# A change to a kernel

A Trainium2 kernel in raw Bass. Each change is traced through the code before it is run; then its result is given, and at the end why.

## The inputs

From the reference program:

~~~python
kernel_name = 'mk_flamingo_gated_d1_seqx_r4_4e4fe0'
~~~

The reference program's inputs, by name, type and shape:

~~~text
x: float32 [2, 1024, 256]
ctx_768: float32 [2, 64, 192]
g_xattn: float32 [1]
g_ffn: float32 [1]
L0_xattn_g_x: float32 [256]
L0_xattn_b_x: float32 [256]
L0_xattn_g_c: float32 [192]
L0_xattn_b_c: float32 [192]
L0_xattn_Wq: float32 [256, 1024]
L0_xattn_Wk: float32 [192, 1024]
L0_xattn_Wv: float32 [192, 1024]
L0_xattn_Wo: float32 [1024, 256]
L0_ffn_router_w: float32 [256, 8]
L0_ffn_router_b: float32 [8]
L0_ffn_w1: float32 [8, 256, 512]
L0_ffn_b1: float32 [8, 512]
L0_ffn_w2: float32 [8, 512, 256]
L0_ffn_b2: float32 [8, 256]
L0_ffn_sw1: float32 [2, 256, 512]
L0_ffn_sb1: float32 [2, 512]
L0_ffn_sw2: float32 [2, 512, 256]
L0_ffn_sb2: float32 [2, 256]
~~~

## The kernel

This version passes the check below. Parts that the changes do not touch are left out, as marked.

~~~python
import numpy as np
import concourse.bass as bass
from concourse import mybir
from contextlib import ExitStack
F32 = mybir.dt.float32
F32R = mybir.dt.float32r
I32 = mybir.dt.int32
U32 = mybir.dt.uint32
ALU = mybir.AluOpType
ACT = mybir.ActivationFunctionType
AX = mybir.AxisListType
P = 128
BATCH, SEQ, D = 2, 1024, 256
TOK = BATCH * SEQ
NT = TOK // P
# ... lines 16 to 20 left out
KC, CK = 2, CDIM // 2
E, S, HID = 8, 2, 512
HC = HID // P
SHC = S * HC
TOPK = 2
DOUBLES = (TOK * TOPK // P - E) // 2
SINGLES = E
MIXED = E // 2
HALF = P // 2
SLOT_TILES = SINGLES + 2 * DOUBLES
SINGLE_SLOTS = SINGLES + MIXED
PAIR_SLOTS = slice(SINGLE_SLOTS, SINGLE_SLOTS + 2 * DOUBLES)
HALF_SLOTS = slice(PAIR_SLOTS.stop, PAIR_SLOTS.stop + 2 * MIXED)
SLOTS = HALF_SLOTS.stop
assert 2 * (SINGLE_SLOTS + 2 * DOUBLES) >= TOK * TOPK // HALF + E - 1
DOUBLE0 = 6
SINGLE1 = DOUBLE0 + 2 * DOUBLES
SUB = 256
TPS = SUB // P
NSUB = TOK // SUB
EARLY = 6
PAIRS = SHC // 2
BANK = 512
INNER = H * DH
EPS = 1e-5
SCALE = 1.0 / np.sqrt(DH)
BIAS_ROWS = E + S
GROUPS = ((0, 2), (2, 4), (4, 8), (8, NT))
# ... lines 49 to 53 left out
NAME_TILES = (E - 1) * NT + TOK * TOPK // P + E - 1
NAME = 3
IN_FLIGHT = 4
TABLE_BATCHES = (0, 1, 2, 3, 4, 12, SLOT_TILES)
COPIES = 3
GAP = 32
BLOCKS = P // GAP
def build(nc, x, ctx, g_xattn, g_ffn, g_x, b_x, g_c, b_c, Wq, Wk, Wv, Wo,
          router_w, router_b, w1, b1, w2, b2, sw1, sb1, sw2, sb2, out):
    st = ExitStack()
    with st:
        def sb(name, shape, dt=F32):
            return st.enter_context(nc.sbuf_tensor(name, shape, dt))
# ... lines 67 to 75 left out
        y_tok = nc.dram_tensor("y_tok", [TOPK * TOK + NAME_TILES * P, D], F32, kind="Internal").ap()
        HT_WORDS, W_WORDS, SW_WORDS = SHC * SUB, E * HC * D, S * KD * HID
        AT_X = 0
        AT_COLS = AT_X + NT * D
        AT_Y = AT_COLS + 2 * KD * SUB
        AT_YT = AT_Y + 2 * KC * INNER
        AT_W = AT_YT + KD * TOK
# ... lines 83 to 86 left out
        AT_W2_HI = AT_YT + EARLY * KD * SUB - W_WORDS
        assert AT_W2_HI >= AT_COLS
        ALIGN = 32
        origin = -(-nc.sbuf_base // ALIGN) * ALIGN
        sb("mapped", [P, END])
# ... lines 92 to 97 left out
        assert NAME_TILES * NAME <= 2 * KD * SUB
        yT = at_words("yT", [P, NT, KD, P], AT_YT)
# ... lines 100 to 104 left out
        w2_raw = at_words("w2_raw", [P, E, HC, D], AT_W2)
        w2_s = split("w2", [P, E, HC, D], AT_W2_HI, AT_W2)
# ... lines 107 to 110 left out
        w2_mixed = at_words("w2_mixed", [P, 2, HC, D], AT_SW + 2 * KD * HID)
        assert 2 * KD * HID + 2 * HC * D == 2 * SW_WORDS
        AT_LATE_Y = AT_YT + EARLY * KD * SUB
# ... lines 114 to 118 left out
        assert HID + 2 * D <= (NSUB - EARLY) * KD * SUB and AT_W2_HI + W_WORDS <= AT_LATE_Y
        sw1_s = [v[:, 0:SW_WORDS].rearrange("p (s k n) -> p s k n", s=S, k=KD) for v in sw_s]
        sw2_s = [v[:, SW_WORDS:].rearrange("p (m n) -> p m n", m=SHC) for v in sw_s]
        wk_sb = at_words("wk_sb", [P, KC, INNER], AT_Y)
        wv_sb = at_words("wv_sb", [P, KC, INNER], AT_Y + KC * INNER)
        wq_sb = at_words("wq_sb", [P, KD, INNER], AT_YT)
        wo_sb = at_words("wo_sb", [P, NPAIR, D], AT_YT + KD * INNER)
        b2_split = at_words("b2_split", [COPIES * GAP, D], AT_Y, F32R)
        def row_of(word, specs):
            got = []
            for name, shape, dt in specs:
                got.append(at_words(name, shape, word, dt))
                word += int(np.prod(shape[1:]))
                word = -(-word // 8) * 8
            return got, word
        (ctx_sb, cn, cnT, kT, wqT), end = row_of(AT_W + 2 * A_WORDS, [
            ("ctx_sb", [P, CDIM], F32), ("cn", [P, CDIM], F32), ("cnT", [P, KC, P], F32),
            ("kT", [P, NPAIR, BATCH * CTX], F32), ("wqT", [P, NPAIR, KD, P], F32)])
        assert end <= AT_W + 4 * A_WORDS
        (Eb0, Eb1, half_sum, zbuf, xn_raw, xn_hi, xn_lo, pt_hi, pt_lo, ybuf, yTb, vbd), scratch = row_of(AT_STEP, [
            ("Eb0", [P, H, CTX], F32), ("Eb1", [P, H, CTX], F32), ("half_sum", [P, H, CTX // 2], F32),
            ("zbuf", [P, 2, D], F32), ("xn_raw", [P, 2, KD, P], F32), ("xn_hi", [P, 2, KD, P], F32R),
            ("xn_lo", [P, 2, KD, P], F32R), ("pt_hi", [P, NPAIR, P], F32R), ("pt_lo", [P, NPAIR, P], F32R),
            ("ybuf", [P, 2, D], F32), ("yTb", [P, 2, KD, P], F32), ("vbd", [P, NPAIR, BATCH, P], F32)])
        Eb = (Eb0, Eb1)
# ... lines 144 to 172 stand in the diff
            return (split(name + "_cols", [P, TPS, KD, P], cols_at, cols_at + KD * SUB),
                    at_words(name + "_stage", [P, 2, 2, SUB], stage_at),
                    split(name + "_hT", [P, SHC, SUB], stage_at + 4 * SUB, stage_at + 4 * SUB + HT_WORDS))
        early = shared_buffers("early", AT_COLS, AT_STEP)
        SUB_WORDS = 2 * KD * SUB + 4 * SUB + 2 * HT_WORDS
# ... lines 178 to 180 left out
        assert 2 * NT * D <= W_WORDS and SUB_WORDS + 2 * KD * SUB <= W_WORDS
        assert 4 * SUB + 2 * HT_WORDS <= W_WORDS
        (hs, hr, xsl, xsT_hi, xsT_lo, ysl, hr_hi, hr_lo, xsT2_lo), end = row_of(AT_STEP, [
            ("hs", [P, HID], F32), ("hr", [P, HC, P], F32), ("xsl", [P, 2, D], F32),
            ("xsT_hi", [P, KD, P], F32R), ("xsT_lo", [P, KD, P], F32R), ("ysl", [P, 2, D], F32),
            ("hr_hi", [P, 2, HC, P], F32R), ("hr_lo", [P, 2, HC, P], F32R), ("xsT2_lo", [P, KD, 2 * P], F32R)])
        AT_HS, AT_HR = AT_STEP, AT_STEP + HID
        AT_XST = AT_HR + HC * P + 2 * D
        AT_HR_HI = AT_XST + 2 * KD * P + 2 * D
        xsl2 = at_words("xsl2", [P, 2, D], AT_HS)
        xsl3 = at_words("xsl3", [P, 2, D], AT_HR_HI + 4 * HC * P)
        hr2 = at_words("hr2", [P, 2, 2 * P], AT_HR)
        xsT2_hi = at_words("xsT2_hi", [P, KD, 2 * P], AT_XST, F32R)
        hr2_hi = at_words("hr2_hi", [P, HC, 2 * P], AT_HR_HI, F32R)
        hr2_lo = at_words("hr2_lo", [P, HC, 2 * P], AT_HR_HI + 2 * HC * P, F32R)
        PAIR_WORDS = 2 * SUB
        assert 2 * D == PAIR_WORDS and 2 * KD * P == PAIR_WORDS and HID + HC * P == 4 * SUB
        assert end <= AT_W2
        ident = sb("ident", [P, P])
        vec_col, cvec_col = sb("vec_col", [P, NVEC]), sb("cvec_col", [CK, NCVEC])
# ... lines 201 to 203 left out
        b1_col = vec_col[:, NVEC - E * HC:]
        b1_cur = sb("b1_cur", [P, 2, HC])
        rw_sb = sb("rw_sb", [P, KD, E])
        rb_bc = sb("rb_bc", [P, E])
        bias_rows = sb("bias_rows", [P, D], F32R)
        gate = sb("gate", [P, 2])
        tg = sb("tg", [P, 2])
        half_tg = sb("half_tg", [P, 1])
        minus_half = sb("minus_half", [P, NT])
        eps_col, warm = sb("eps_col", [P, 1]), sb("warm", [P, 1])
        stc, mvc, vec, rc = sb("stc", [P, 6]), sb("mvc", [P, 2]), sb("vec", [P, 1]), sb("rc", [P, 1])
        st2, mv2, ve2, r2 = sb("st2", [P, 2, 6]), sb("mv2", [P, 2, 2]), sb("ve2", [P, 2]), sb("r2", [P, 2])
        pos = sb("pos", [P, TOPK, NT], I32)
        emap = sb("emap", [P, SLOTS], I32)
        name_tile = sb("name_tile", [P, SLOTS], I32)
        named = sb("named", [P, TOPK, NT, NAME])
        table = sb("table", [P, SLOT_TILES, NAME])
        table_mixed = sb("table_mixed", [P, MIXED, NAME])
        comb = sb("comb", [P, NT, BIAS_ROWS])
        comb_s = sb("comb_s", [P, 2, TPS, GAP], F32R)
        comb_t = sb("comb_t", [P, 2, TPS * GAP])
        block_of = sb("block_of", [P, BLOCKS])
        bias_w = sb("bias_w", [P, 2, SUB], F32R)
        ld_ctx, ld_cvec, ld_v, ld_o, ld_small, ld_late, rows_moved = (
            sem(n) for n in ("ld_ctx", "ld_cvec", "ld_v", "ld_o", "ld_small", "ld_late", "rows_moved"))
# ... lines 229 to 234 left out
        LATE_LOADS = 2 + 2 + 2 + 2 * COPIES
# ... lines 236 to 261 left out
        tables_ready, rank_read, runs_ready = sem("tables_ready"), sem("rank_read"), sem("runs_ready")
        route, chosen_ready, count_psum, dif_ready, ex_ready, pos_ready, routed_all = (
            sem(n) for n in ("route", "chosen_ready", "count_psum", "dif_ready", "ex_ready", "pos_ready", "routed_all"))
# ... lines 265 to 270 left out
        NAMES_MADE = 5 + 2 * TOPK
        ROWS_CLEARED, NO_NAMES_MADE, VBD_CLEARED = NAMES_MADE + 2, NAMES_MADE + 5, NAMES_MADE + 6
        table_loaded = [sem(f"table_loaded{i}") for i in range(len(TABLE_BATCHES) - 1)]
# ... lines 274 to 299 left out
        def peeled(t):
            return isinstance(t, int)
# ... lines 302 to 322 left out
        def attention(eng, step, before={}):
# ... lines 324 to 336 left out
        SPLIT = 2
# ... lines 338 to 344 left out
        DELAY = 3
# ... lines 346 to 367 left out
        def routed(eng, step, double, before={}):
# ... lines 369 to 381 left out
        assert LAST == EARLY + 1
        ACC, LAST_ACC = 6, 2
        GROUPS_OUT = (3, 0, 1, 2)
        assert EARLY * TPS == 3 * GROUP_OUT
        def group(g):
            return slice(g * GROUP_OUT, (g + 1) * GROUP_OUT)
        def tiles_before(s, par):
            return (s // 2) * 16 if peeled(s) else (s - par) * 8
        @block.sync
        def _(sp):
# ... lines 392 to 417 left out
            for n in range(COPIES):
                sp.dma_start(b2_rows[n * GAP:n * GAP + E, :], b2).then_inc(ld_late, 16)
                sp.dma_start(b2_rows[n * GAP + E:n * GAP + BIAS_ROWS, :], sb2).then_inc(ld_late, 16)
            sp.wait_ge(counters, NO_NAMES_MADE)
            sp.dma_start(names.rearrange("(p j) c -> p j c", p=P), no_names[:, :, :]).then_inc(names_filled, 16)
            def move_rows():
                sp.wait_ge(b2_ready, 2)
                sp.wait_ge(counters, ROWS_CLEARED)
                for b in range(BLOCKS):
                    for n in range(COPIES):
                        first = b * GAP + n * BIAS_ROWS
                        sp.dma_start(bias_rows[first:first + BIAS_ROWS, :].bitcast(F32),
                                     b2_split[n * GAP:n * GAP + BIAS_ROWS, :].bitcast(F32)).then_inc(rows_moved, 16)
# ... lines 431 to 443 left out
            sp.wait_ge(routed_all, 1)
            sp.wait_ge(pos_ready, TOPK * len(RANKED))
# ... lines 446 to 453 left out
            def experts_of(m):
                for a in range(2):
                    sp.load(expert_regs[a], emap[0:1, at(HALF_SLOTS.start + 2 * m + a)])
                return [sp.snap(r, min_val=0, max_val=E - 1) for r in expert_regs]
            def load_mixed_names(m):
                for a in range(2):
                    sp.load(half_regs[a], name_tile[0:1, at(HALF_SLOTS.start + 2 * m + a)])
# ... lines 461 to 483 left out
                                 ).then_inc(w2m_loaded, 16)
            def bring_back(part, lo, done):
                kept, home = (sw_lo_kept, sw_s[1]) if lo else (sw_hi_kept, sw_s[0])
                piece = slice(part * SW_WORDS, (part + 1) * SW_WORDS)
                sp.dma_start(home[:, piece].bitcast(F32), kept[:, piece]).then_inc(done, 16)
# ... lines 489 to 495 stand in the diff
                sp.load(regs[n], name_tile[0:1, entry(s):entry(s) + 1])
                row = sp.snap(regs[n], min_val=0, max_val=NAME_TILES - 1)
                sp.dma_start(table[:, s, :], name_tiles[at(row)].rearrange("a p c -> p (a c)")
                             ).then_inc(table_loaded[batch_of(s)[0]], 16)
            for m in range(MIXED):
                load_mixed_first(m)
                load_mixed_second(m)
            sp.wait_ge(pe_mixed, (MIXED - 1) * 4 + GIVEN)
            bring_back(0, False, sw1_back)
            sp.wait_ge(ym_stored, 16 * MIXED)
# ... lines 506 to 513 left out
            sp.wait_ge(ym_stored, 16 * MIXED)
            for g in GROUPS_OUT:
                for i in range(TOPK):
# ... lines 517 to 529 left out
        def _(pool):
# ... lines 531 to 539 left out
            nc.gpsimd.tensor_scalar(vec[:, :], mvc[:, 1:2], EPS, None, ALU.add).then_inc(crc_ready, 1)
# ... lines 541 to 547 left out
            nc.gpsimd.iota(iota_slot_i[:, HALF_SLOTS], [[-2, MIXED], [1, 2]], base=2 * MIXED - 2, channel_multiplier=0
                           ).then_inc(counters, 1)
            for k in range(TOPK):
# ... lines 551 to 558 left out
            nc.gpsimd.iota(no_names[:, :, 1:2].bitcast(I32), [[1, NAME_TILES], [1, 1]], base=TOPK * TOK,
                           channel_multiplier=NAME_TILES).then_inc(counters, 1)
            def twice_first(n_group):
                first, end = GROUPS[n_group]
                g, n = slice(first, end), n_group * 6
                pool.wait_ge(mv1_ready, end)
                nc.gpsimd.tensor_scalar(ve1[:, g], mv1[:, g, 1], EPS, None, ALU.add).then_inc(r1_step, 1)
                pool.wait_ge(r1_step, n + 1)
                nc.gpsimd.tensor_tensor(ra[:, g], ve1[:, g], minus_half[:, g], ALU.pow).then_inc(r1_step, 1)
                pool.wait_ge(r1_step, n + 2)
                nc.gpsimd.tensor_tensor(rq[:, g], ra[:, g], ra[:, g], ALU.mult).then_inc(r1_step, 1)
            def twice_last(n_group):
                first, end = GROUPS[n_group]
                g, n = slice(first, end), n_group * 6
                pool.wait_ge(r1_step, n + 3)
                nc.gpsimd.tensor_tensor(rq[:, g], rq[:, g], mv1[:, g, 1], ALU.mult).then_inc(r1_step, 1)
                pool.wait_ge(r1_step, n + 4)
                nc.gpsimd.tensor_scalar(rq[:, g], rq[:, g], EPS, None, ALU.add).then_inc(r1_step, 1)
                pool.wait_ge(r1_step, n + 5)
                nc.gpsimd.tensor_tensor(rb[:, g], rq[:, g], minus_half[:, g], ALU.pow).then_inc(r1_step, 1)
                pool.wait_ge(r1_step, n + 6)
                nc.gpsimd.tensor_tensor(r1[:, g], ra[:, g], rb[:, g], ALU.mult).then_inc(r1_ready, 1)
# ... lines 581 to 588 left out
            def step(i, par, has, fixed, turn=False):
                q = 1 - par
                def scale_rows():
                    if has(i - 1):
                        pool.wait_ge(mv2_ready, i)
                        nc.gpsimd.tensor_tensor(ve2[:, q:q + 1], mv2[:, q, 1:2], eps_col[:, :], ALU.add).then_inc(r2_ready, 1)
# ... lines 595 to 597 left out
                def halves():
                    if has(i + 1):
# ... lines 600 to 602 left out
                        nc.gpsimd.tensor_tensor(half_sum[:, :, :], Eb[q][:, :, 0:CTX // 2], Eb[q][:, :, CTX // 2:], ALU.add
# ... lines 604 to 612 left out
                def normalise():
                    if has(i + 1):
                        pool.wait_ge(rcp_ready, i + 2)
                        for g in range(2):
                            heads = slice(g * H // 2, (g + 1) * H // 2)
                            nc.gpsimd.tensor_tensor(Eb[q][:, heads, :], Eb[q][:, heads, :],
                                                    rinv[:, q, heads].unsqueeze(2).broadcast_to([P, H // 2, CTX]), ALU.mult
# ... lines 620 to 643 left out
            turns = [(n, k, t) for n in range(len(RANKED)) for k in range(TOPK) for t in range(NT)[RANKED[n]]]
            def name(first, end):
                for n, k, t in turns[first:end]:
                    pool.wait_ge(pos_ready, n * TOPK + k + 1)
# ... lines 648 to 658 left out
            def gather(s):
# ... lines 660 to 664 left out
                d = (s - DOUBLE0) // 2
# ... lines 666 to 681 left out
            def gather_mixed(m):
                pool.wait_ge(tm_loaded, 32 * MIXED)
                if m:
                    pool.wait_ge(pe_mixed, (m - 1) * 4 + TURNED)
                else:
                    pool.wait_ge(late_kept, 32)
                nc.gpsimd.indirect_dma_start(rows_mixed[:, :], None, y_rows,
                                             bass.IndirectOffsetOnAxis(ap=table_mixed[:, m, 0:1].bitcast(I32), axis=0)
                                             ).then_inc(rm_loaded, 16)
            def scatter_mixed(m):
                pool.wait_ge(act_mixed, m * 3 + ACT_OUT)
                nc.gpsimd.indirect_dma_start(y_tok, bass.IndirectOffsetOnAxis(ap=table_mixed[:, m, 1:2].bitcast(I32), axis=0),
                                             y_mixed[:, :], None).then_inc(ym_stored, 16)
# ... lines 695 to 698 left out
            for s in range(DOUBLE0):
                if s + 2 < DOUBLE0:
                    gather(s + 2)
                if s >= DOUBLE0 - 2:
                    gather(s + 4)
                if s >= 3:
# ... lines 705 to 724 stand in the diff
                    if d + 3 == DOUBLES:
                        gather(SINGLE1 + n)
                if d % 2 and (d + 1) // 2 < MIXED:
                    gather_mixed((d + 1) // 2)
            for s in range(SINGLE1 + 1, SLOT_TILES):
# ... lines 730 to 735 left out
        def _(act):
# ... lines 737 to 740 left out
            for v, n in ((sb1.rearrange("s (m p) -> (s m) p", p=P), SHC), (g_x.rearrange("(k p) -> k p", p=P), KD),
                         (b_x.rearrange("(k p) -> k p", p=P), KD), (b1.rearrange("e (m p) -> (e m) p", p=P), E * HC)):
# ... lines 743 to 790 left out
            def step(i, par, has, fixed, turn=False):
# ... lines 792 to 823 left out
                if has(i - 3):
                    act.wait_ge(idx_ready, i - 2)
                    nc.scalar.activation(val[:, at(i - 3), :].rearrange("p a k -> p (a k)"), v8[:, q, 0:TOPK], ACT.Copy
                                         ).then_inc(top_kept, 1)
                    nc.scalar.activation(idx[:, at(i - 3), :].rearrange("p a k -> p (a k)"), i8[:, q, 0:TOPK], ACT.Copy
# ... lines 829 to 846 left out
            def w1_copy(e):
                if e == 0:
                    act.wait_ge(ld_w1, 16)
                nc.scalar.activation(w1_s[0][:, e, :, :], w1_raw[:, e, :, :], ACT.Copy).then_inc(w1_hi_ready, 1)
            W2_FREE = {1: 0, 2: 0, 3: 0, 4: 0, 5: 2, 6: 4, 7: 6, 0: 6}
# ... lines 852 to 857 stand in the diff
            def activations(j, buffers):
                _, stage, _ = buffers
                for u in range(2):
                    last = nc.scalar.activation(stage[:, j % 2, u, :], bank[2 + j][:, u * SUB:(u + 1) * SUB], ACT.Gelu,
                                                bias=sb1_col[:, 2 * j + u:2 * j + u + 1])
# ... lines 863 to 867 left out
            def shared(c, buffers, pairs=range(PAIRS), copies=(), ahead=None):
                for j in pairs:
# ... lines 870 to 872 left out
                    if not (peeled(c) and (c in (0, LAST) and j < 2)):
# ... lines 874 to 892 left out
            def exponent(n):
                act.wait_ge(dif_ready, n + 1)
                nc.scalar.activation(ex[:, RANKED[n]], dif[:, RANKED[n]], ACT.Exp).then_inc(ex_ready, 1)
# ... lines 896 to 910 left out
            def copies(c):
                return ([lambda e=e: w1_copy(e) for e in W1_HI.get(c, ())]
                        + [lambda e=e: w2_copy(e) for e in W2_HI.get(c, ())])
# ... lines 914 to 920 left out
            def output(s, par):
                act.wait_ge(ye_psum, s + 1)
                if not peeled(s) or s >= 2:
# ... lines 924 to 930 left out
            def step(s, par):
                if s + 1 == DOUBLE0:
# ... lines 933 to 945 left out
                act.wait_ge(ht_psum, s + 1 if s < DOUBLE0 else s + 1 - 2 * DOUBLES)
# ... lines 947 to 949 left out
                for m in range(HC):
# ... lines 951 to 957 left out
            def double(d, par, s, j, u=None):
# ... lines 959 to 965 left out
                def kept(h):
                    act.wait_ge(ht_raw, s + (h + 1))
                    if d == 0:
                        act.wait_ge(ye_psum, DOUBLE0 - 1 + h)
                    elif h == 0:
                        act.wait_ge(half_used, s - DOUBLE0)
# ... lines 972 to 1015 left out
        def _(pe):
# ... lines 1017 to 1306 left out
            pe.wait_ge(rows_moved, BLOCKS * COPIES * 16)
# ... lines 1308 to 1310 left out
            def turn(s, par):
                pe.wait_ge(xsl_loaded[par], 16 * (s // 2 + 1) if s < DOUBLE0 else 16 * (s // 2 + 1) - 16 * (DOUBLES // 2))
# ... lines 1313 to 1379 left out
            def step(s, par):
# ... lines 1381 to 1411 left out
                pe.wait_ge(h_ready, s + 1 if s < DOUBLE0 else s + 1 - 2 * DOUBLES)
# ... lines 1413 to 1417 left out
            def double(d, par, s, j, u=None):
                pe.wait_ge(xt_lo, s + 2)
                if d == 0:
                    pe.wait_ge(h_ready, DOUBLE0)
                else:
                    pe.wait_ge(ht_raw, s - 2)
                pe.wait_ge(w1_moved, s + (2 - DOUBLE0))
                for m in range(HC):
                    if m == HC // 2 and u == 0:
                        pe.wait_ge(act_mixed, j * 3 + ACT_FREE)
                    if m == HC // 2 and d == DOUBLES - 3:
                        pe.wait_ge(act_mixed, MIXED * 3 + ACT_FREE)
# ... lines 1430 to 1512 left out
        def _(dve):
# ... lines 1514 to 1523 left out
            def rank_tables():
# ... lines 1525 to 1528 left out
                nc.vector.tensor_scalar(cnT[0:CK, 1, :], bank[CN_BANKS[1]][0:CK, 0:P], gc_col[:, 1:2], bc_col[:, 1:2],
                                        ALU.mult, ALU.add).then_inc(cnt_ready, 1)
# ... lines 1531 to 1534 left out
                nc.vector.tensor_copy(iota_e[:, :], iota_e_i[:, :]).then_inc(tables_ready, 1)
                nc.vector.tensor_copy(iota_tile[:, :], iota_tile_i[:, :]).then_inc(tables_ready, 1)
                nc.vector.tensor_copy(iota_slot[:, :], iota_slot_i[:, :]).then_inc(tables_ready, 1)
                dve.wait_ge(tables_ready, TABLES - 1)
                nc.vector.tensor_scalar(first_row[:, :], iota_e[:, :], float(TOK), None, ALU.mult).then_inc(tables_ready, 1)
# ... lines 1540 to 1546 left out
            def moments(first, end):
                for t in range(first, end):
                    dve.wait_ge(st1_ready, t + 1)
                    nc.vector.bn_aggr(mv1[:, t, :], st1[:, t, :]).then_inc(mv1_ready, 1)
# ... lines 1551 to 1585 left out
            def step(i, par, has, fixed, turn=False):
# ... lines 1587 to 1597 left out
                def maximum():
                    if has(i + 2):
                        alone()
                        dve.wait_ge(s_psum, i + 3)
                        nc.vector.tensor_reduce(mx[:, par, :], scores, AX.X, ALU.max).then_inc(max_ready, 1)
# ... lines 1603 to 1645 left out
                if has(i + 1):
                    alone()
                    dve.wait_ge(half_ready, i + 2)
                    nc.vector.tensor_reduce(sm[:, q, :], half_sum[:, :, :], AX.X, ALU.add).then_inc(sum_ready, 1)
                    dve.wait_ge(sum_ready, i + 2)
                    nc.vector.reciprocal(rinv[:, q, :], sm[:, q, :]).then_inc(rcp_ready, 1)
# ... lines 1652 to 1658 left out
                if has(i - 2):
# ... lines 1660 to 1662 left out
                    nc.vector.tensor_tensor(lg[:, par, :], bank[0][:, 0:E], rb_bc[:, :], ALU.add).then_inc(l_ready, 1)
                    alone()
                    dve.wait_ge(l_ready, i - 1)
                    nc.vector.max(v8[:, par, :], lg[:, par, :]).then_inc(val_ready, 1)
# ... lines 1667 to 1675 left out
                if has(i - 2):
                    alone()
                    dve.wait_ge(val_ready, i - 1)
                    nc.vector.max_index(i8[:, par, :], v8[:, par, :], lg[:, par, :]).then_inc(idx_ready, 1)
            dve.wait_ge(r1_ready, 1)
            count = [0]
            def link(ins):
                count[0] += 1
                ins.then_inc(route, 1)
                dve.wait_ge(route, count[0])
# ... lines 1686 to 1696 left out
            def choose(n):
# ... lines 1698 to 1701 left out
                nc.vector.tensor_tensor(dif[:, g], val[:, g, 1], val[:, g, 0], ALU.subtract).then_inc(dif_ready, 1)
# ... lines 1703 to 1705 left out
                nc.vector.tensor_tensor(chosen[:, g, :], oh[:, 0, g, :], oh[:, 1, g, :], ALU.add).then_inc(chosen_ready, 1)
# ... lines 1707 to 1716 left out
            def read_counts(n, ahead, totals):
# ... lines 1718 to 1723 left out
                nc.vector.tensor_tensor(place[:, g, :], ahead, tot[:, g, :], ALU.subtract).then_inc(rank_read, 1)
            def rank(n):
# ... lines 1726 to 1732 left out
                while d < RANK_TILES:
                    link(nc.vector.tensor_tensor(runs[1 - a][:, PADT:, :], runs[a][:, PADT:, :],
                                                 runs[a][:, PADT - d:PADT + RANK_TILES - d, :], ALU.add))
                    a, d = 1 - a, 2 * d
                assert a == 1
                dve.wait_ge(rank_read, n + 1)
                link(nc.vector.tensor_tensor(place[:, g, :], place[:, g, :], runs[a][:, PADT:, :], ALU.add))
            def position(n, k):
                g = RANKED[n]
                link(nc.vector.tensor_tensor(picked[:, k, g, :], oh[:, k, g, :], place[:, g, :], ALU.mult))
                link(nc.vector.tensor_reduce(pos_f[:, k, g], picked[:, k, g, :], AX.X, ALU.add))
                nc.vector.tensor_copy(pos[:, k, g], pos_f[:, k, g]).then_inc(pos_ready, 1)
# ... lines 1745 to 1752 left out
            def bias_weights(c, *later):
                tiles = [comb[:, bass.ds(b * TPS, TPS), :] for b in (c, *later)]
                for n, part in enumerate(tiles):
                    halves = comb_s[:, n, :, 0:COPIES * BIAS_ROWS].rearrange("p t (n e) -> p t n e", n=COPIES)
                    last = nc.vector.tensor_copy(halves[:, :, 0::2, :], part.unsqueeze(2).broadcast_to([P, TPS, 2, BIAS_ROWS]))
# ... lines 1758 to 1768 left out
                for n in range(1 + len(later)):
                    last = nc.vector.tensor_tensor(
                        bias_w[:, n, :].rearrange("p (t b j) -> p t b j", t=TPS, b=BLOCKS),
                        comb_t[:, n, :].rearrange("p (t j) -> p t j", t=TPS).unsqueeze(2).broadcast_to([P, TPS, BLOCKS, GAP]),
                        block_of[:, :].unsqueeze(1).unsqueeze(3).broadcast_to([P, TPS, BLOCKS, GAP]), ALU.mult)
                last.then_inc(cur_ready, 1)
            def add_shared(c, t, done):
                dve.wait_ge(acc_psum, c * TPS + (t + 1))
                row = xs_all[:, at(c * TPS + t), :].rearrange("p a d -> p (a d)")
                nc.vector.scalar_tensor_tensor(row, bank[6 + t][:, 0:D], half_tg[:, 0:1], row, ALU.mult, ALU.add
                                               ).then_inc(done, 1)
            def add_later(c):
                dve.wait_ge(bias_psum, c - DELAY + 1)
                for t in range(TPS):
                    row = xs_all[:, at((c - DELAY) * TPS + t), :].rearrange("p a d -> p (a d)")
                    nc.vector.scalar_tensor_tensor(row, bank[1][:, t * D:(t + 1) * D], half_tg[:, 0:1], row, ALU.mult,
                                                   ALU.add)
# ... lines 1786 to 1799 left out
            for counted, tiles in ((upto, any_e), (upto_half[:, :], tiles_e)):
                if tiles is tiles_e:
                    link(nc.vector.tensor_scalar(upto_half[:, :], upto, -float(HALF), None, ALU.add))
                link(nc.vector.tensor_tensor(full_tile[:, :, :], counted.unsqueeze(2).broadcast_to([P, E, NT]),
                                             iota_tile[:, :].unsqueeze(1).broadcast_to([P, E, NT]), ALU.is_gt))
                link(nc.vector.tensor_reduce(tiles[:, :], full_tile[:, :, :], AX.X, ALU.add))
            hidden_rest(1, 1, early)
            for k in range(TOPK):
                link(nc.vector.tensor_tensor(ohp[:, k, :, :], oh[:, k, :, :],
                                             prob[:, k, :].unsqueeze(2).broadcast_to([P, NT, E]), ALU.mult))
            link(nc.vector.tensor_tensor(place[:, :, :], ohp[:, 0, :, :], ohp[:, 1, :, :], ALU.add))
            link(nc.vector.memset(comb[:, :, :], 1.0))
            link(nc.vector.tensor_scalar(comb[:, :, 0:E], place[:, :, :], float(S), None, ALU.mult))
# ... lines 1813 to 1815 left out
            link(nc.vector.tensor_copy(run_e[0][:, 0, PADE:], tiles_e[:, :]))
            link(nc.vector.tensor_reduce(run_e[0][:, 1, PADE:], full_tile[:, :, 1::2], AX.X, ALU.add))
            link(nc.vector.tensor_tensor(run_e[0][:, 2, PADE:], any_e[:, :], tiles_e[:, :], ALU.subtract))
            f, d = 0, 1
            while d < E:
                link(nc.vector.tensor_tensor(run_e[1 - f][:, :, PADE:], run_e[f][:, :, PADE:],
                                             run_e[f][:, :, PADE - d:PADE + E - d], ALU.add))
                f, d = 1 - f, 2 * d
            ends, pairs, odd_halves = (run_e[f][:, n, PADE:] for n in range(3))
            in_pairs = run_e[1 - f][:, 1, :]
            link(nc.vector.tensor_scalar(in_pairs[:, PADE:], pairs, float(DOUBLES), 2.0, ALU.min, ALU.mult))
            link(nc.vector.tensor_tensor(ends_s[:, :], ends, in_pairs[:, PADE:], ALU.subtract))
            link(nc.vector.tensor_tensor(two_u[:, :], in_pairs[:, PADE:], in_pairs[:, PADE - 1:PADE + E - 1], ALU.subtract))
            link(nc.vector.tensor_scalar(unused[:, 1, :], two_u[:, :], -1.0, float(NT), ALU.mult, ALU.add))
            link(nc.vector.tensor_scalar(unused[:, 0, :], tiles_e[:, :], -1.0, float(NT), ALU.mult, ALU.add))
            link(nc.vector.tensor_tensor(unused[:, 0, 0:E - 1], unused[:, 0, 0:E - 1], two_u[:, 1:E], ALU.add))
            whole = slice(0, PAIR_SLOTS.stop)
            parts = ((slice(0, SINGLE_SLOTS), ends_s[:, 0:E - 1]), (PAIR_SLOTS, in_pairs[:, PADE:PADE + E - 1]))
            for part, stops in parts:
                size = part.stop - part.start
                link(nc.vector.tensor_tensor(passed[:, part, :], iota_slot[:, part].unsqueeze(2).broadcast_to([P, size, E - 1]),
                                             stops.unsqueeze(1).broadcast_to([P, size, E - 1]), ALU.is_ge))
            link(nc.vector.tensor_reduce(emap_f[:, whole], passed[:, whole, :], AX.X, ALU.add))
            for n, (part, _) in enumerate(parts):
                size = part.stop - part.start
                link(nc.vector.tensor_tensor(passed[:, part, :], passed[:, part, :],
                                             unused[:, n, 0:E - 1].unsqueeze(1).broadcast_to([P, size, E - 1]), ALU.mult))
# ... lines 1843 to 1859 stand in the diff
                link(nc.vector.tensor_scalar(spilt[:, :], moved_f[:, over], 2.0, None, ALU.mult))
                link(nc.vector.tensor_tensor(change[:, 0, :, :], spilt[:, :].unsqueeze(2).broadcast_to(shape),
                                             iota_e[:, 0:2].unsqueeze(1).broadcast_to(shape), ALU.add))
            def blend(n, all_slots, whole_tiles):
                of_halves = all_slots[:, HALF_SLOTS].rearrange("p (m a) -> p m a", a=2)
                link(nc.vector.tensor_tensor(change[:, n, :, :], whole_tiles, of_halves, ALU.subtract))
                link(nc.vector.tensor_tensor(change[:, n, :, :], change[:, n, :, :],
                                             spills[:, :].unsqueeze(2).broadcast_to(shape), ALU.mult))
                link(nc.vector.tensor_tensor(of_halves, of_halves, change[:, n, :, :], ALU.add))
# ... lines 1869 to 1877 stand in the diff
                dve.wait_ge(w2_hi_ready, W2_SPLIT.index(e) + 1)
                nc.vector.tensor_tensor(w2_s[1][:, e, :, :], w2_raw[:, e, :, :], w2_s[0][:, e, :, :].bitcast(F32),
                                        ALU.subtract).then_inc(w2_ready, 1)
            def w1_rest(e):
                dve.wait_ge(w1_hi_ready, e + 1)
                nc.vector.tensor_tensor(w1_s[1][:, e, :, :], w1_raw[:, e, :, :], w1_s[0][:, e, :, :].bitcast(F32),
                                        ALU.subtract).then_inc(w1_ready, 1)
            def hidden_rests(c, buffers, with_later=False, rests=(), ahead=None):
                for j in range(PAIRS):
# ... lines 1887 to 1896 stand in the diff
                    add_later(c)
            def rests(c):
                return ([lambda e=e: w1_rest(e) for e in W1_LO.get(c, ())]
                        + [lambda e=e: w2_rest(e) for e in W2_LO.get(c, ())])
            def add_step(c):
                for t in range(TPS):
                    add_shared(c, t, acc_free)
            hidden_rests(SPLIT, early, rests=rests(SPLIT), ahead=SPLIT + 1)
            for c in range(DELAY, DELAY + len(LATER)):
# ... lines 1906 to 1921 left out
            def bias_of(n, par):
                return nc.vector.tensor_copy(b1_cur[:, par, :], b1_col[:, bass.ds(expert(n) * HC, HC)])
# ... lines 1924 to 1933 left out
            def step(s, par):
                if s != SINGLE1:
                    bias_and_hidden(s, par)
                if s + 1 < SLOT_TILES:
                    fetch(s + 1, entry(s + 1))
                    if s + 1 == DOUBLE0:
# ... lines 1940 to 1944 left out
                if s == DOUBLE0 - 3:
# ... lines 1946 to 1951 left out
                if s == DOUBLE0 - 2:
                    fetch(3, entry(tile_of(1)))
                    move_weights(1, 0)
                if s == DOUBLE0 - 1:
# ... lines 1956 to 1958 left out
            def double(d, par, s, j, u=None):
# ... lines 1960 to 1963 left out
                if d == 0:
                    hidden_left(DOUBLE0 - 1, 1)
# ... lines 1966 to 1970 left out
                if more:
                    fetch(2 + par, s + (4 + SINGLE_SLOTS - DOUBLE0))
# ... lines 1973 to 1988 left out
            def mixed_hidden(m):
                dve.wait_ge(w2m_loaded, m * 64 + 64)
                dve.wait_ge(pe_mixed, m * 4 + HIDDEN)
                nc.vector.tensor_tensor(h_mixed[:, :], bank[HM_BANK][:, :], h_mixed[:, :], ALU.add).then_inc(hm_ready, 1)
# ... lines 1993 to 2001 left out
            def add_got(n):
                g = GROUPS_OUT[n]
                dve.wait_ge(got[g], 16 * TOPK)
                nc.vector.tensor_tensor(y_got[0][:, group(g), :], y_got[0][:, group(g), :], y_got[1][:, group(g), :],
                                        ALU.add).then_inc(summed, 1)
                dve.wait_ge(summed, 2 * n + 1)
                nc.vector.tensor_tensor(xs_all[:, group(g), :], xs_all[:, group(g), :], y_got[0][:, group(g), :],
                                        ALU.add).then_inc(summed, 1)
            def add_last(c, acc):
                for t in range(TPS):
                    dve.wait_ge(acc_psum, c * TPS + (t + 1))
                    nc.vector.scalar_tensor_tensor(xs_all[:, c * TPS + t, :], bank[acc + t][:, 0:D], half_tg[:, 0:1],
                                                   xs_all[:, c * TPS + t, :], ALU.mult, ALU.add).then_inc(out_ready, 1)
# ... lines 2015 to 2041 left out
~~~

## The check

Each version is built for the chip and then run in the instruction-level simulator with its race detector on. The run must end, and the outputs must be finite and agree with the reference within bounds. A version can fail by a data race, a semaphore race, a deadlock, NaN or inf, wrong values, a read of memory that it has not written, or a refusal by the build. The simulator fills memory that was never written with NaN and refuses most reads of bytes that still belong to an earlier tile.

## Change 1, to the kernel above

~~~diff
--- before.py
+++ after.py
@@ -144,29 +144,36 @@
         NVEC, NCVEC = SHC + 2 * KD + E * HC, 2 * KC
         PADT, PADE = RANK_TILES // 2, E // 2
         (vec_rows, cvec_rows, b2_rows, st1, ones, before, iota_e_i, iota_tile_i, iota_slot_i,
-         iota_e, iota_tile, iota_slot, oh, chosen, run_a0, run_a1, run_b0, run_b1, run_e0, run_e1, full_tile, tiles_e, any_e, upto_half, tot, place, picked, pos_f, passed,
-         emap_f, first_row, unused, two_u, ends_s, moved_f, spills, spilt, change, val, idx, prob, dif, ex, den, mv1, ve1, ra, rq, rb, r1, mx, sm, rinv, lg, v8, i8), end = row_of(scratch, [
+         iota_tile, oh, chosen, run_a0, run_a1, run_b0, run_b1, run_e0, full_tile, any_e, upto_half, tot, place, picked, pos_f, passed,
+         first_row, two_u, val, idx, prob, dif, ex, den, mv1, ve1, ra, rq, rb, r1, mx, sm, rinv, lg, v8, i8), end = row_of(scratch, [
              ("vec_rows", [NVEC, P], F32), ("cvec_rows", [NCVEC, CK], F32),
              ("b2_rows", [COPIES * GAP, D], F32),
              ("st1", [P, NT, 6], F32), ("ones", [P, P], F32),
              ("before", [P, P], F32),
              ("iota_e_i", [P, E], I32), ("iota_tile_i", [P, NT], I32), ("iota_slot_i", [P, SLOTS], I32),
-             ("iota_e", [P, E], F32), ("iota_tile", [P, NT], F32), ("iota_slot", [P, SLOTS], F32),
+             ("iota_tile", [P, NT], F32),
              ("oh", [P, TOPK, NT, E], F32), ("chosen", [P, NT, E], F32),
              ("run_a0", [P, PADT + RANK_TILES, E], F32), ("run_a1", [P, PADT + RANK_TILES, E], F32),
              ("run_b0", [P, PADT + RANK_TILES, E], F32), ("run_b1", [P, PADT + RANK_TILES, E], F32),
-             ("run_e0", [P, 3, PADE + E], F32), ("run_e1", [P, 3, PADE + E], F32),
-             ("full_tile", [P, E, NT], F32), ("tiles_e", [P, E], F32), ("any_e", [P, E], F32), ("upto_half", [P, E], F32),
+             ("run_e0", [P, 3, PADE + E], F32), ("full_tile", [P, E, NT], F32), ("any_e", [P, E], F32), ("upto_half", [P, E], F32),
              ("tot", [P, NT, E], F32), ("place", [P, NT, E], F32), ("picked", [P, TOPK, NT, E], F32),
-             ("pos_f", [P, TOPK, NT], F32), ("passed", [P, SLOTS, E - 1], F32), ("emap_f", [P, SLOTS], F32), ("first_row", [P, E], F32), ("unused", [P, 3, E], F32), ("two_u", [P, E], F32), ("ends_s", [P, E], F32),
-             ("moved_f", [P, SLOTS], F32),
-             ("spills", [P, MIXED], F32), ("spilt", [P, MIXED], F32), ("change", [P, 2, MIXED, 2], F32),
+             ("pos_f", [P, TOPK, NT], F32), ("passed", [P, SLOTS, E - 1], F32), ("first_row", [P, E], F32), ("two_u", [P, E], F32),
              ("val", [P, NT, TOPK], F32), ("idx", [P, NT, TOPK], F32), ("prob", [P, TOPK, NT], F32),
              ("dif", [P, NT], F32), ("ex", [P, NT], F32), ("den", [P, NT], F32),
              ("mv1", [P, NT, 2], F32), ("ve1", [P, NT], F32), ("ra", [P, NT], F32), ("rq", [P, NT], F32),
              ("rb", [P, NT], F32), ("r1", [P, NT], F32), ("mx", [P, 2, H], F32), ("sm", [P, 2, H], F32),
              ("rinv", [P, 2, H], F32), ("lg", [P, 2, E], F32), ("v8", [P, 2, 8], F32), ("i8", [P, 2, 8], U32)])
         assert AT_W2 <= scratch and end <= END, (scratch, end, END)
+        iota_e, iota_slot, tiles_e, ends_s = (sb(name, [P, n]) for name, n in (
+            ("iota_e", E), ("iota_slot", SLOTS), ("tiles_e", E), ("ends_s", E)))
+        MAP_EXPERT = 4
+        AT_MAP = AT_W2_HI + MAP_EXPERT * HC * D
+        run_e1 = sb("run_e1", [P, 3, PADE + E])
+        (emap_f, moved_f, unused, passed_h, spills, spilt, change), end = row_of(AT_MAP, [
+            ("emap_f", [P, SLOTS], F32), ("moved_f", [P, SLOTS], F32), ("unused", [P, 3, E], F32),
+            ("passed_h", [P, 2 * MIXED, E - 1], F32),
+            ("spills", [P, MIXED], F32), ("spilt", [P, MIXED], F32), ("change", [P, 2, MIXED, 2], F32)])
+        assert AT_Y + int(np.prod([COPIES, GAP])) <= AT_MAP and end <= min(AT_MAP + HC * D, AT_YT)
         run_t, run_e = ((run_a0, run_a1), (run_b0, run_b1)), (run_e0, run_e1)
         ohp = picked
         def shared_buffers(name, cols_at, stage_at):
@@ -489,7 +496,8 @@
             sp.wait_ge(scattered, 16 * TOPK * NT)
             regs = [sp.alloc_register(f"names{n}") for n in range(IN_FLIGHT)]
             for s in range(SLOT_TILES):
-                if s == DOUBLE0:
+                if s == TABLE_BATCHES[-2]:
+                    sp.wait_ge(routed_all, 2)
                     for m in range(MIXED):
                         load_mixed_names(m)
                 n = s % IN_FLIGHT
@@ -705,20 +713,19 @@
                     scatter(s - 3)
                 if s in (2, 3):
                     gather(s + 4)
+            gather_mixed(0)
             scatter(DOUBLE0 - 3)
             for n in range(2):
                 gather(tile_of(2) + n)
             scatter(DOUBLE0 - 2)
             for n in range(2):
                 gather(tile_of(3) + n)
-            gather_mixed(0)
             scatter(DOUBLE0 - 1)
             for d in range(1, DOUBLES):
-                m = (d - 1) // 2
-                if d % 2 and 1 <= m <= MIXED:
-                    scatter_mixed(m - 1)
                 for n in range(2):
                     scatter(tile_of(d - 1) + n)
+                if d % 2 == 0 and d // 2 <= MIXED:
+                    scatter_mixed(d // 2 - 1)
                 for n in range(2):
                     if d + 3 < DOUBLES:
                         gather(tile_of(d + 3) + n)
@@ -852,6 +859,8 @@
             def w2_copy(e):
                 if e == W2_SPLIT[0]:
                     act.wait_ge(ld_w2, 16)
+                if e == MAP_EXPERT:
+                    act.wait_ge(routed_all, 2)
                 if W2_FREE[e]:
                     act.wait_ge(cols_ready, W2_FREE[e])
                 nc.scalar.activation(w2_s[0][:, e, :, :], w2_raw[:, e, :, :], ACT.Copy).then_inc(w2_hi_ready, 1)
@@ -1843,17 +1852,19 @@
             link(nc.vector.tensor_reduce(moved_f[:, whole], passed[:, whole, :], AX.X, ALU.add))
             link(nc.vector.tensor_tensor(moved_f[:, whole], moved_f[:, whole], iota_slot[:, whole], ALU.add))
             link(nc.vector.tensor_scalar(moved_f[:, 0:SINGLE_SLOTS], moved_f[:, 0:SINGLE_SLOTS], two_u[:, 0:1], None, ALU.add))
+            link(nc.vector.tensor_copy(emap[:, whole], emap_f[:, whole]))
+            nc.vector.tensor_copy(name_tile[:, whole], moved_f[:, whole]).then_inc(routed_all, 1)
             over = slice(SINGLES, SINGLE_SLOTS)
             size, shape = 2 * MIXED, [P, MIXED, 2]
             def halves_passed():
                 link(nc.vector.tensor_tensor(unused[:, 2, 0:E - 1], tiles_e[:, 1:E], tiles_e[:, 0:E - 1], ALU.subtract))
                 link(nc.vector.tensor_scalar(unused[:, 2, 0:E - 1], unused[:, 2, 0:E - 1], float(NT), None, ALU.add))
-                link(nc.vector.tensor_tensor(passed[:, HALF_SLOTS, :], iota_slot[:, HALF_SLOTS].unsqueeze(2).broadcast_to([P, size, E - 1]),
+                link(nc.vector.tensor_tensor(passed_h[:, :, :], iota_slot[:, HALF_SLOTS].unsqueeze(2).broadcast_to([P, size, E - 1]),
                                              odd_halves[:, 0:E - 1].unsqueeze(1).broadcast_to([P, size, E - 1]), ALU.is_ge))
-                link(nc.vector.tensor_reduce(emap_f[:, HALF_SLOTS], passed[:, HALF_SLOTS, :], AX.X, ALU.add))
-                link(nc.vector.tensor_tensor(passed[:, HALF_SLOTS, :], passed[:, HALF_SLOTS, :],
+                link(nc.vector.tensor_reduce(emap_f[:, HALF_SLOTS], passed_h[:, :, :], AX.X, ALU.add))
+                link(nc.vector.tensor_tensor(passed_h[:, :, :], passed_h[:, :, :],
                                              unused[:, 2, 0:E - 1].unsqueeze(1).broadcast_to([P, size, E - 1]), ALU.mult))
-                link(nc.vector.tensor_reduce(moved_f[:, HALF_SLOTS], passed[:, HALF_SLOTS, :], AX.X, ALU.add))
+                link(nc.vector.tensor_reduce(moved_f[:, HALF_SLOTS], passed_h[:, :, :], AX.X, ALU.add))
             def whole_in_halves():
                 link(nc.vector.tensor_scalar(moved_f[:, HALF_SLOTS], moved_f[:, HALF_SLOTS], tiles_e[:, 0:1], 2.0, ALU.add, ALU.mult))
                 link(nc.vector.tensor_scalar(spills[:, :], iota_slot[:, over], ends_s[:, E - 1:E], None, ALU.is_lt))
@@ -1869,9 +1880,9 @@
             def map_done():
                 blend(0, moved_f, change[:, 0, :, :])
                 blend(1, emap_f, emap_f[:, over].unsqueeze(2).broadcast_to(shape))
-                link(nc.vector.tensor_copy(emap[:, :], emap_f[:, :]))
-                nc.vector.tensor_copy(name_tile[:, :], moved_f[:, :]).then_inc(routed_all, 1)
-            map_parts = {0: halves_passed, 1: whole_in_halves, 2: map_done}
+                link(nc.vector.tensor_copy(emap[:, HALF_SLOTS], emap_f[:, HALF_SLOTS]))
+                nc.vector.tensor_copy(name_tile[:, HALF_SLOTS], moved_f[:, HALF_SLOTS]).then_inc(routed_all, 1)
+            map_parts = {(DELAY, 1): halves_passed, (DELAY, 2): whole_in_halves, (DELAY, 3): map_done}
             for t in range(TPS):
                 add_shared(1, t, acc_free)
             def w2_rest(e):
@@ -1887,10 +1898,9 @@
                     hidden_rest(c, j, buffers)
                     if j == 0 and not (peeled(c) and c >= EARLY):
                         bias_weights(*((c, c - DELAY) if with_later else (c,)))
-                    if peeled(c) and c == SPLIT:
-                        map_parts.get(j, lambda: None)()
                     if j == PAIRS - 2 and ahead:
                         columns_rest(ahead, buffers)
+                    map_parts.get((c, j), lambda: None)()
                     for rest in rests[PAIRS - 2:] if j == PAIRS - 1 else rests[j - 1:j] if j else ():
                         rest()
                 if with_later:
~~~

### Trace

1. The hunks in order.
- Layout: `iota_e`, `iota_slot`, `tiles_e`, `ends_s` and `run_e1` become separate `sb` tensors. `emap_f`, `moved_f`, `unused`, the new `passed_h`, `spills`, `spilt` and `change` move to `AT_MAP`.
- Sync engine: the mixed names load at s == `TABLE_BATCHES[-2]`, after `routed_all` 2.
- Pool: `gather_mixed(0)` moves ahead, and `scatter_mixed` moves to even d, after the pair's scatters.
- ScalarE: `w2_copy(4)` waits for `routed_all` 2.
- VectorE: the whole slots of `emap` and `name_tile` are written early with `routed_all` 1. The halves follow with `routed_all` 2.
- VectorE: the map parts go to (3,1), (3,2), (3,3), after `columns_rest`.

2. Sizes at `AT_MAP`. DOUBLES = (32-8)/2 = 12, SINGLE_SLOTS = 12, PAIR_SLOTS = 12..36, HALF_SLOTS = 36..44, SLOTS = 44. With rounding to 8 words, `row_of` gives emap_f 48, moved_f 48, unused 24, passed_h 56, spills 8, spilt 8, change 16. The sum is 208 words, against HC*D = 1024 for one expert.

3. What lies under it? W_WORDS = 8192 and EARLY*KD*SUB = 3072, so AT_W2_HI = AT_YT-5120 and AT_MAP = AT_YT-1024. `assert AT_W2_HI >= AT_COLS` requires 1024 + 4*INNER >= 5120, so INNER >= 1024 and AT_Y <= AT_YT-4096. Both new asserts hold.
The assert counts COPIES*GAP = 96 words, while a partition row of `b2_split` is D = 256 words. Even so, AT_Y+256 lies well below AT_MAP, so the loose formula does no harm. Early columns fill AT_COLS..AT_Y and yT starts at AT_YT. The printed tenant is the tail of `wv_sb`.

4. Can the `wv_sb` reads still be running when `unused` or `emap_f` is first written? V is formed before attention uses it. VectorE has by then consumed `s_psum`, the router logits and the rank counts, all from later matmuls on the in-order PE queue. The Trainium skill states that matmuls complete in program order. The lines that form V are left out, but the phase is far behind.

5. Is scratch read after its release? The row at `scratch` overlays `w2_raw`, and `routed_all` 1 now comes earlier. Operands of the late parts are:
- `halves_passed` reads `tiles_e`, `iota_slot`, `odd_halves`, and writes `unused`, `passed_h`, `emap_f`, `moved_f`.
- `odd_halves` is `run_e[f]`. With d = 1, 2, 4, f goes 0, 1, 0, 1, so it is `run_e1`, which is now outside scratch. `in_pairs` is in `run_e0` and is last read before the release.
- `whole_in_halves` reads `moved_f`, `tiles_e`, `iota_slot`, `ends_s`, `iota_e`, `spilt`; `blend` reads `change`, `spills`, `emap_f`, `moved_f`.
None of these is in the scratch row. `two_u`, `passed` and `iota_tile` are last used before the release, and their instructions are each followed by a `route` wait. The set of moved names matches the late reads exactly.

6. Do other engines read scratch when the W2 load can start? The sync engine also waits for `pos_ready, TOPK * len(RANKED)`, which covers `pos_f`. `ex` was consumed by VectorE, and `prob` feeds `ohp` before the release. Whether Pool or ScalarE copies `prob` into `named` is in omitted lines and stays unjudged.

7. Is each new operand written first? `unused[:,0]` and `[:,1]` are fully written, and `unused[:,2,0:7]` is written before use. `passed_h[:,:,:]` is 8 by 7 and is written by the is_ge before its reduce, matching size = 2*MIXED = 8. `moved_f[:,over]` and `emap_f[:,over]` are slots 8..12, inside `whole`. The pads of `run_e1` are cleared in omitted lines, under the same name. All operands start at partition 0 in SBUF and have the same dtypes as before.

8. `emap` and `name_tile` are split at slot 36. `link` orders the first emap copy before the name_tile copy that raises `routed_all` to 1. The second pair touches 36..44 only, so table loads from slots below 36 do not overlap it. The mixed loads read slots from 36 and sit behind `sp.wait_ge(routed_all, 2)`. Both increments are on the one VectorE queue, so thresholds 1 and 2 have one meaning each.

9. Does w2 expert 4 overwrite the map too early? `w2_copy(4)` writes AT_MAP..AT_MAP+1024. `if e == MAP_EXPERT: act.wait_ge(routed_all, 2)` stands ahead of it. The last map reader raises that count, and the emap copy before it is linked. This closes the overlap.

10. Can that wait deadlock? `routed_all` 2 comes at c = 3, j = 3 on VectorE, after `hidden_rest(3, 3)`, which needs ScalarE's activations for the pair. If ScalarE ran `w2_copy(4)` before its last c = 3 pair, both would stop. The `W2_HI` and `W2_SPLIT` tables are left out. Before the change the W2 load followed (2,2), which suggests the copies come later than c = 3, though the printed lines do not prove it. No printed line gives the cycle.

11. Do the map parts run? PAIRS = 4, so j reaches 3. `range(DELAY, ...)` starts at c = 3 if `LATER` is non-empty, and `map_parts.get((c, j), ...)` finds three keys once each, in the order 1, 2, 3. `W1_LO.get(c, ())` already looks c up as a key.

12. The sync engine at s = 12 waits for VectorE at (3,3). Tables 0..11, hence batches up to index 4 (4..12), are issued before it. VectorE's c = 3 work needs `rows_moved`, which is also issued earlier. The printed loop shows no cycle.

13. Pool, `gather_mixed(0)`: it waits for `tm_loaded` 32*4 and `late_kept` 32, then blocks `scatter(3)` behind it. `tm_loaded` comes from the sync engine after step 12's wait. No printed producer of either needs scatter 3, 4 or 5. `late_kept`'s producer is omitted.

14. Pool, `scatter_mixed`: before, d = 3, 5, 7, 9 gave m = 0..3. Now d = 2, 4, 6, 8 gives 0..3, four in all, so `ym_stored` still reaches 16*MIXED.
At d = 2 the order is the scatters of double 1, then mixed 0, then the gathers of double 5. Doubles up to 4 are already gathered (d = 1 issues 4). PE's waits at d = DOUBLES-3 = 9 for MIXED*3 suggest mixed m ends with double 2m+2, so mixed 0 needs doubles up to 2 and a turn or so ahead. The gathers of 5 are not among them. At d = 8, mixed 3 needs double 8, with 10 gathered at d = 7. `gather_mixed(1)` at d = 1 still precedes.

15. Weighing: no printed line yields a fault. The riskiest new access is the map sitting in expert 4 of `w2_s[0]`, closed by `act.wait_ge(routed_all, 2)`. The remaining doubt is the hidden copy schedule (a deadlock) and hidden scratch readers (a race). The forecast is that the version passes.

Verdict before the run: it passes the check (chance of passing: 77 in 100).

### Result

The version passed the check. It also gave the right result on a Trainium2 chip.

## Why change 1 passed

A near version failed with a data race:

~~~text
RaceCondition: Single-core race (core 0)
WRITE(wv_sb_73) without proper synchronization with prior op WRITE(run_e0_138) which is DVE instruction #9, but this WRITE is only synchronized with DVE instructions through #0. The current op is SDMA packets on HWDGE queue of SP (qSPDynamicHW) engines 0,1,2,3,4,5,6,7,8,9,10,11,12,13,14,15 (#8 on engine 0).
Prior Instruction I-6102 : DVE Memset out=[dt.float32@run_e0_138_set:[[36, 128], [1, 36]]] mode=Const constant=0  update:S[tables_ready]++1
[cut]
~~~

From that version to this one:

~~~diff
--- before.py
+++ after.py
@@ -145,5 +145,5 @@
         PADT, PADE = RANK_TILES // 2, E // 2
         (vec_rows, cvec_rows, b2_rows, st1, ones, before, iota_e_i, iota_tile_i, iota_slot_i,
-         iota_tile, oh, chosen, run_a0, run_a1, run_b0, run_b1, full_tile, any_e, upto_half, tot, place, picked, pos_f, passed,
+         iota_tile, oh, chosen, run_a0, run_a1, run_b0, run_b1, run_e0, full_tile, any_e, upto_half, tot, place, picked, pos_f, passed,
          first_row, two_u, val, idx, prob, dif, ex, den, mv1, ve1, ra, rq, rb, r1, mx, sm, rinv, lg, v8, i8), end = row_of(scratch, [
              ("vec_rows", [NVEC, P], F32), ("cvec_rows", [NCVEC, CK], F32),
@@ -156,5 +156,5 @@
              ("run_a0", [P, PADT + RANK_TILES, E], F32), ("run_a1", [P, PADT + RANK_TILES, E], F32),
              ("run_b0", [P, PADT + RANK_TILES, E], F32), ("run_b1", [P, PADT + RANK_TILES, E], F32),
-             ("full_tile", [P, E, NT], F32), ("any_e", [P, E], F32), ("upto_half", [P, E], F32),
+             ("run_e0", [P, 3, PADE + E], F32), ("full_tile", [P, E, NT], F32), ("any_e", [P, E], F32), ("upto_half", [P, E], F32),
              ("tot", [P, NT, E], F32), ("place", [P, NT, E], F32), ("picked", [P, TOPK, NT, E], F32),
              ("pos_f", [P, TOPK, NT], F32), ("passed", [P, SLOTS, E - 1], F32), ("first_row", [P, E], F32), ("two_u", [P, E], F32),
@@ -169,6 +169,6 @@
         MAP_EXPERT = 4
         AT_MAP = AT_W2_HI + MAP_EXPERT * HC * D
-        (run_e0, run_e1, emap_f, moved_f, unused, passed_h, spills, spilt, change), end = row_of(AT_MAP, [
-            ("run_e0", [P, 3, PADE + E], F32), ("run_e1", [P, 3, PADE + E], F32),
+        run_e1 = sb("run_e1", [P, 3, PADE + E])
+        (emap_f, moved_f, unused, passed_h, spills, spilt, change), end = row_of(AT_MAP, [
             ("emap_f", [P, SLOTS], F32), ("moved_f", [P, SLOTS], F32), ("unused", [P, 3, E], F32),
             ("passed_h", [P, 2 * MIXED, E - 1], F32),
~~~

The break could most easily come from the region at `AT_MAP`, which lies over the tail of `wv_sb` and is later rewritten as expert 4 of `w2_s[0]`. Nothing placed there may be written before the `wv_sb` load and its readers are done.

In the near version `row_of(AT_MAP, ...)` began with `run_e0` and `run_e1`. The message names the pair: a DVE Memset over 36 words of `run_e0`, an early instruction that counts into `tables_ready`, and the SP queue's DMA write of `wv_sb`. That DMA is synchronized with no DVE instruction past #0, while the Memset is #9. The rule comes from the message: two writes to the same bytes need an ordering.

This version has `run_e1 = sb("run_e1", [P, 3, PADE + E])` and puts `run_e0` back in the scratch row. No printed line writes the names left at `AT_MAP` before the routing arithmetic, late on VectorE.

`run_e1` needs storage that outlives scratch: `odd_halves` is a view of it, read after `routed_all` 1 permits the load over scratch. `run_e0` is last read before that release.

At the far end, `if e == MAP_EXPERT: act.wait_ge(routed_all, 2)` keeps the expert 4 copy behind the last map read. No run shows that wait removed: not run.

The trace in hindsight. The forecast was right. Steps 3, 4, 5 and 9 decided it: tenant of `AT_MAP`, late first writes, `odd_halves` in `run_e1` outside scratch, and the wait on `routed_all` 2.



The gap is in step 4. It tested only late writes against readers of `wv_sb`, and never asked whether a buffer at `AT_MAP` is also written at start-up, against the `wv_sb` load. That is the near version's race, on `run_e0`. The clear of the `run_e1` pads that step 7 mentions is not such a write here, because `run_e1` is now a tensor of its own.

Steps 4, 6, 7, 10 and 13 rested partly on left-out lines. Step 10's view of the copy schedule and step 14's timing of the mixed tiles were guesses. The pass settles the deadlock doubts of steps 10, 12, 13 and 14 and step 6's scratch readers in the simulator; the chip run separately gave the right result.

To carry over. When scratch buffers are moved onto an address whose earlier tenant is filled by DMA, find each moved buffer's very first write, start-up memsets included, and check that it is ordered with that load, as well as checking the late reads and the next tenant.
